# A change to a kernel

A Trainium2 kernel in raw Bass. Each change is traced through the code before it is run; then its result is given, and at the end why.

## The inputs

From the reference program:

~~~python
kernel_name = 'mk_xattn_ffn_d2_seqx_r8_5345d4'
~~~

The reference program's inputs, by name, type and shape:

~~~text
x: float32 [128, 64, 128]
ctx_1024: float32 [128, 64, 128]
L0_xattn_wq: float32 [128, 128]
L0_xattn_wk: float32 [128, 128]
L0_xattn_wv: float32 [128, 128]
L0_xattn_wo: float32 [128, 128]
L0_ffn_w1: float32 [512, 128]
L0_ffn_b1: float32 [512]
L0_ffn_w2: float32 [128, 512]
L0_ffn_b2: float32 [128]
L1_xattn_ln1_g: float32 [128]
L1_xattn_ln1_b: float32 [128]
L1_xattn_ln2_g: float32 [128]
L1_xattn_ln2_b: float32 [128]
L1_xattn_Wq: float32 [128, 1024]
L1_xattn_Wkv: float32 [128, 2048]
L1_xattn_Wo: float32 [1024, 128]
L1_ffn_Wg: float32 [128, 8]
L1_ffn_bg: float32 [8]
L1_ffn_W1: float32 [8, 128, 512]
L1_ffn_b1: float32 [8, 512]
L1_ffn_W2: float32 [8, 512, 128]
L1_ffn_b2: float32 [8, 128]
~~~

## The kernel

This version passes the check below. Parts that the changes do not touch are left out, as marked.

~~~python
import numpy as np
import concourse.bass as bass
from concourse import mybir
from contextlib import ExitStack
F32 = mybir.dt.float32
BF16 = mybir.dt.bfloat16
F16 = mybir.dt.float16
I32 = mybir.dt.int32
U32 = mybir.dt.uint32
ALU = mybir.AluOpType
ACT = mybir.ActivationFunctionType
AX = mybir.AxisListType
P = 128
BATCH, SEQ, D = 128, 64, 128
TILES = BATCH * SEQ // P
GT = 4
GROUPS = TILES // GT
# ... lines 18 to 21 left out
EXPERTS = 8
# ... lines 23 to 64 left out
    for part in range(3):
# ... lines 66 to 73 left out
def known(*values):
    return all(isinstance(v, int) for v in values)
# ... lines 76 to 83 left out
def wait(eng, sem, value):
    if not known(value) or value > 0:
        eng.wait_ge(sem, value)
# ... lines 87 to 92 left out
def load_weights(nc, s, dram):
    sem = s.sem
    w_const, w_l0, w_bit, w_attn, w_moe = [sem(n) for n in ("w_const", "w_l0", "w_bit", "w_attn", "w_moe")]
    s.w_moe = w_moe
    bit_abs, bit_sum, bit_q, bit_t, bit_tc = [sem(n) for n in ("bit_abs", "bit_sum", "bit_q", "bit_t", "bit_tc")]
    pr_t, pr_tc, pr_m, pr_mh, pr_mc = [sem(n) for n in ("prep_transposed", "prep_copied", "prep_fused", "prep_high", "prep_stored")]
    b1_t = sem("moe_b1_transposed")
    with ExitStack() as ctx:
        sb = lambda name, shape, dt=F32: ctx.enter_context(nc.sbuf_tensor(name, shape, dt))
# ... lines 102 to 115 left out
        def _(sp):
# ... lines 117 to 133 left out
            for u in range(2):
                for half in range(2):
                    of = "ln2" if half == u else "ln1"
                    rows = slice(64 * half, 64 * half + 64)
                    sp.dma_start(s.ln_g[rows, u, :], dram[f"L1_xattn_{of}_g"].partition_broadcast(64)).then_inc(w_l0, 16)
                    sp.dma_start(s.ln_b[rows, u, :], dram[f"L1_xattn_{of}_b"].partition_broadcast(64)).then_inc(w_l0, 16)
# ... lines 140 to 153 left out
        def _(dve):
# ... lines 155 to 159 left out
            dve.tensor_reduce(absum[:, 1:2], w2[:], AX.X, ALU.add, apply_absolute_value=True).then_inc(bit_abs, 1)
# ... lines 161 to 180 left out
            for n in range(8):
# ... lines 182 to 185 left out
                dve.tensor_tensor(to[:, 1, heads, :], src, to[:, 0, heads, :], ALU.subtract).then_inc(pr_mc, 1)
        @block.scalar
        def _(act):
            for n in range(8):
# ... lines 190 to 193 left out
                act.activation(to[:, 0, heads, :], src, ACT.Copy).then_inc(pr_mh, 1)
        @block.tensor
        def _(pe):
# ... lines 197 to 217 left out
            for n in range(8):
                if n >= 2:
                    pe.wait_ge(pr_mc, n - 1)
                for k in range(4):
                    h = 8 * (n % 4 // 2) + 2 * k + n % 2
                    rows = slice(64 * (h % 2), 64 * (h % 2) + 64)
# ... lines 224 to 226 left out
def first_layer(nc, s, dram):
    sem = s.sem
    x_loaded = [sem(f"a_x_loaded{n}") for n in range(2)]
    c_loaded = [sem(f"a_c_loaded{n}") for n in range(2)]
# ... lines 231 to 233 left out
    ma = {n: sem("a_" + n) for n in a_names.split()}
    mb = {n: sem("b_" + n) for n in b_names.split()}
    w_in, w_high, w_split = [sem(n) for n in ("moe_w_in", "moe_w_high", "moe_w_split")]
    with ExitStack() as ctx:
        sb = lambda name, shape, dt=F32: ctx.enter_context(nc.sbuf_tensor(name, shape, dt))
        cs = [sb(f"a_ctx{n}", [P, GT, D]) for n in range(2)]
        xn = [sb(f"a_xn{n}", [P, GT, D]) for n in range(2)]
# ... lines 241 to 250 left out
        rstd = sb("a_rstd", [P, GT])
# ... lines 252 to 294 left out
        LO, HI, LAST = 10, 14, GROUPS + 4
# ... lines 296 to 299 left out
        def _(sp):
# ... lines 301 to 303 left out
            for g in range(GROUPS):
# ... lines 305 to 307 left out
                sp.dma_start(s.xg(g), xv[:, bass.ts(g, GT), :]).then_inc(x_loaded[k], 16)
                sp.dma_start(cs[k][0:64, :, :], cv[1, :, bass.ts(g, GT), :]).then_inc(c_loaded[k], 16)
                sp.dma_start(cs[k][64:128, :, :], cv[0, :, bass.ts(g, GT), :]).then_inc(c_loaded[k], 16)
# ... lines 311 to 322 left out
        def _(pool):
            def norm(g, k):
# ... lines 325 to 331 left out
                pool.tensor_tensor(xn[k][:], xn[k][:], rep(rstd[:], 2, D), ALU.mult).then_inc(ma["xn"], 1)
            def spread(g, k):
                pool.wait_ge(ma["weights"], g + 1)
                wait(pool, ma["rows"], g - 1)
# ... lines 336 to 367 left out
            def add_bias(i, k, g):
                if at(i, k, -4):
                    pool.wait_ge(mb["q2"], at(i, k, -4)[0] + 1)
                pool.tensor_tensor(s.xg(g), s.xg(g), rep(s.bit_b2[:], 1, GT), ALU.add).then_inc(mb["xb2"], 1)
# ... lines 372 to 393 left out
            def step(i, k):
# ... lines 395 to 412 left out
        def _(dve):
# ... lines 414 to 427 left out
            def choose(g):
                if known(g):
                    dve.wait_ge(ma["top"], g + 1)
# ... lines 431 to 435 left out
                dve.tensor_tensor(ev[:], v8[:, :, 0:TOP], v8[:, :, 0:1].broadcast_to([P, NSEQ, TOP]), ALU.subtract).then_inc(ma["ev"], 1)
# ... lines 437 to 451 left out
            def add_mixed(g):
                dve.wait_ge(ma["out"], g + 1)
                dve.tensor_tensor(s.xg(g), s.xg(g), MIX[:].rearrange("p (j d) -> p j d", j=GT), ALU.add).then_inc(ma["x1"], 1)
# ... lines 455 to 461 left out
            def centre(g):
                dve.tensor_tensor(xc[:], s.xg(g), mv[:, :, 0:1].broadcast_to([P, GT, D]), ALU.subtract)
                dve.drain()
                dve.tensor_reduce(am[:], xc[:], AX.X, ALU.max, apply_absolute_value=True).then_inc(mb["amax"], 1)
# ... lines 466 to 481 left out
            def hidden(g, k, new):
                for j in range(GT):
                    if new and j == GT - 1:
                        dve.wait_ge(ma["top"], new[0] + 1)
                    dve.wait_ge(mb["gelu"], 4 * g + j + 1)
                    dve.tensor_reduce(am2[:, j:j + 1], ge[k][:, j, :], AX.X, ALU.max, apply_absolute_value=True).then_inc(mb["amax2"], 1)
# ... lines 488 to 518 left out
            def step(i, k):
# ... lines 520 to 560 left out
        def _(act):
# ... lines 562 to 570 left out
            def copy_spectrum(g, k, j):
                act.wait_ge(ma["spec"], 4 * g + j + 1)
                act.activation(spec[k][:, j, :, :], SP_B[j % 2][:, 0:3 * P].rearrange("p (a c) -> p a c", a=3), ACT.Copy).then_inc(ma["spec_copied"], 1)
            def copy_kk(g, h):
                act.wait_ge(ma["qk"], 2 * g + h + 1)
                wait(act, ma["prod"], 2 * g + h - 1)
                act.activation(kk[h][:], KK[:].rearrange("p (b c) -> p b c", b=4), ACT.Copy).then_inc(ma["kk_copied"], 1)
# ... lines 578 to 587 left out
            def step(i, k):
                new, old, b, done = at(i, k, 0), at(i, k, -1), at(i, k, -3), at(i, k, -4)
                if b:
# ... lines 591 to 593 left out
                    act.activation(qt[b[1]][:, GT * P:GT * P + P], PT[:, GT * P:GT * P + P], ACT.Copy).then_inc(mb["qt_copied"], 1)
# ... lines 595 to 618 left out
                if old:
                    act.wait_ge(ma["rows"], old[0] + 1)
                    wait(act, ma["mixed"], old[0])
                    act.activation(rows_sb[:].rearrange("p b r -> p (b r)"), MIX[:], ACT.Copy).then_inc(ma["rows_copied"], 1)
                if new:
                    act.wait_ge(ma["ct"], g + 1)
                    wait(act, ma["vt"], g)
                    act.activation(ct[:], CV[:], ACT.Copy).then_inc(ma["ct_copied"], 1)
# ... lines 627 to 634 left out
                if old:
                    act.wait_ge(ma["mixed"], old[0] + 1)
                    wait(act, ma["out"], old[0])
                    act.activation(mixed[:].rearrange("p b r -> p (b r)"), MIX[:], ACT.Copy).then_inc(ma["mixed_copied"], 1)
                if done:
                    copy_hidden(done[0], 0)
                if new:
                    act.wait_ge(ma["corr"], g + 1)
                    wait(act, ma["ev"], g)
                    act.activation(corr[:].rearrange("p b l -> p (b l)"), CORR[:], ACT.Copy).then_inc(ma["top"], 1)
# ... lines 645 to 648 left out
                if known(i) and 0 < 2 * i + k <= EXPERTS:
                    high_weights(2 * i + k - 1)
                if new:
                    act.wait_ge(ma["vt"], g + 1)
                    wait(act, ma["mixed"], g)
                    act.activation(vt[:], CV[:], ACT.Copy).then_inc(ma["vt_copied"], 1)
            walk(act, 0, LAST, 2, LO, HI, step)
        @block.tensor
        def _(pe):
# ... lines 658 to 669 left out
            def spectrum(i, k, g):
                pe.wait_ge(ma["xn"], g + 1)
# ... lines 672 to 674 left out
                for j in range(GT):
                    wait(pe, ma["spec_copied"], 4 * g + j - 1)
                    pe.matmul(SP_B[j % 2][:, 0:P], xn[k][:, j, :], s.dft_q, start=True, stop=True)
# ... lines 678 to 693 left out
            def spread_rows(g, k):
# ... lines 695 to 698 left out
                last.then_inc(ma["rows"], 1)
# ... lines 700 to 710 left out
            def mix_values(g):
                for j in range(GT):
                    for u in range(2):
                        col, b = P * j + 64 * (1 - u), 2 * j + u
                        for par in range(2):
                            half = slice(64 * par, 64 * par + 64)
                            last = pe.matmul(MIX[half, SEQ * b:SEQ * b + SEQ], vt[half, col:col + 64], rows_sb[half, b, :], start=True, stop=True)
                last.then_inc(ma["mixed"], 1)
            def correlate(g, k):
                pe.wait_ge(ma["prod"], 2 * g + 2)
                wait(pe, ma["top"], g)
# ... lines 722 to 730 left out
            def expand(i, k, g, p, j):
# ... lines 732 to 737 left out
                if known(g) and 4 * g + j == 0:
# ... lines 739 to 759 left out
            def step(i, k):
# ... lines 761 to 796 left out
                    contract(done[0], 1)
            walk(pe, 0, LAST, 2, LO, HI, step)
def cross_attention(nc, s, ctx_in, picks, tab):
    sem = s.sem
    c_loaded = [sem(f"c_ctx_loaded{n}") for n in range(4)]
    names = ("stats rstd kvn kv kvt kvt_copied g g_high g_copied s max exp rden pn pt pt_high pt_copied o o_high o_copied w x3")
# ... lines 803 to 809 stand in the diff
        parts = lambda name, shape: [sb(name + part, shape, F16) for part in ("high", "rest")]
        cs = [sb(f"c_rows{n}", [P, 2, D]) for n in range(4)]
        kv = [sb(f"c_kv{n}", [P, 2, D]) for n in range(4)]
        kvs = [sb(f"c_kv_parts{n}", [P, 2, 2, D], F16) for n in range(4)]
        kvt = [sb(f"c_kvT{n}", [P, 2, 4, 64], F16) for n in range(2)]
        gs = [parts(f"c_g{n}", [P, 2, HEADS1, SEQ]) for n in range(2)]
# ... lines 816 to 822 left out
        nmax = [sb(f"c_nmax{n}", [P, 4]) for n in range(4)]
        den = [sb(f"c_den{n}", [P, 4]) for n in range(4)]
        rden = [sb(f"c_rden{n}", [P, 4]) for n in range(4)]
        r_bn = sb("r_bn", [P, GT, 6])
        r_mv = sb("r_mv", [P, GT, 2])
# ... lines 828 to 834 stand in the diff
        eq = sb("r_eq", [P, 2, GT, EXPERTS])
        mask = sb("r_mask", [P, GT, EXPERTS], F16)
        picked = sb("r_picked", [P, EXPERTS])
# ... lines 838 to 845 stand in the diff
        tl = sb("r_tiles", [P, EXPERTS])
        cum = sb("r_cum", [P, EXPERTS])
        one8 = sb("r_one8", [P, EXPERTS])
# ... lines 849 to 855 stand in the diff
        KVB = KVR[:].bitcast(F16)
        LOGITS = RANKS = KVR[:, 0:GT * EXPERTS]
        cvw = ctx_in.rearrange("(t two) s d -> two t s d", two=2)
        def number(i, k, off, limit):
            v = 16 * i + k + off
            return None if known(i) and not 0 <= v < limit else (v, (k + off) % 16)
        def tile(i, k, off):
            if (k + off) % 4:
                return None
            v = 4 * i + (k + off) // 4
# ... lines 866 to 885 stand in the diff
                t = 4 * i + k
                if not (known(i) and i == 0):
                    sp.wait_ge(m["kvn"], t - 3)
                for half in range(2):
                    rows = slice(64 * half, 64 * half + 64)
                    sp.dma_start(cs[k][rows, 1 - half, :], cvw[1 - half, t, :, :]).then_inc(c_loaded[k], 16)
                    sp.dma_start(cs[k][rows, half, :], s.xg(i)[rows, k, :]).then_inc(c_loaded[k], 16)
            walk(sp, 0, TILES, 4, 4, TILES, step)
        @block.gpsimd
        def _(pool):
            def step(i, k):
                if n := number(i, k, AT_PN, CHUNKS):
# ... lines 898 to 900 left out
                if t := tile(i, k, AT_RSTD):
# ... lines 902 to 906 left out
                    pool.tensor_tensor(b[:], b[:], norm_add[:], ALU.add)
                    pool.drain()
                    pool.tensor_tensor(b[:], b[:], s.mhalf[:, 0:2], ALU.pow).then_inc(m["rstd"], 1)
                if t := tile(i, k, AT_KV):
                    v, r, _ = t
                    pool.wait_ge(m["kvn"], v + 1)
                    pool.tensor_tensor(kv[r][:], kv[r][:], s.ln_g[:], ALU.mult)
                    pool.drain()
                    wait(pool, m["o"], 4 * (v - 3))
                    pool.tensor_tensor(kvs[r][:, 0, :, :], kv[r][:], s.ln_b[:], ALU.add)
                    pool.drain()
# ... lines 918 to 944 stand in the diff
                pool.memset(norm_mul[rows_of, 1 - half:2 - half], 1.0)
                pool.memset(norm_add[rows_of, half:half + 1], EPS * EPS)
# ... lines 947 to 955 stand in the diff
                    dve.wait_ge(m["w"], 4 * v + 4)
                    dve.tensor_tensor(s.xg(g)[:, r, :], s.xg(g)[:, r, :], WB[:, 0:P], ALU.add).then_inc(m["x3"], 1)
                if n := number(i, k, AT_S, CHUNKS):
# ... lines 959 to 968 stand in the diff
                    v, r = n
                    dve.wait_ge(m["exp"], v + 1)
                    dve.reciprocal(rden[r % 4][:], den[r % 4][:]).then_inc(m["rden"], 1)
                if n := number(i, k, AT_G, CHUNKS):
                    v, r = n
                    hi, lo = [part[:, :, 4 * (r % 4):4 * (r % 4) + 4, :].rearrange("p a h c -> p a (h c)") for part in gs[r // 4 % 2]]
                    dve.wait_ge(m["g_high"], v + 1)
                    dve.scalar_tensor_tensor(lo, GB[r % 2][:].rearrange("p (a n) -> p a n", a=2), 0.125, hi,
                                             ALU.mult, ALU.subtract).then_inc(m["g_copied"], 1)
                if n := number(i, k, AT_PT, CHUNKS):
# ... lines 979 to 981 left out
                    dve.tensor_tensor(lo[:], PT[:], hi[:], ALU.subtract).then_inc(m["pt_copied"], 1)
                if n := number(i, k, AT_O, CHUNKS):
                    v, r = n
                    half, b = r % 2, r // 2 % 2
                    hi, lo = [part[:, 8 * half:8 * half + 8, 64 * b:64 * b + 64] for part in os_[r // 4 % 2]]
                    dve.wait_ge(m["o_high"], v + 1)
                    dve.tensor_tensor(lo, OB[:].rearrange("p (h c) -> p h c", h=8), hi, ALU.subtract).then_inc(m["o_copied"], 1)
# ... lines 989 to 996 left out
                if t := tile(i, k, AT_KVN):
                    v, r, g = t
                    a, b = mv[r % 2], rst[r % 2]
                    dve.wait_ge(m["rstd"], v + 1)
                    wait(dve, m["kv"], v - 3)
                    for n in range(2):
# ... lines 1003 to 1009 stand in the diff
                        for j in (2 * half, 2 * half + 1):
# ... lines 1011 to 1045 stand in the diff
            dve.memset(one8[:], 1.0)
            dve.memset(zero[:], 0.0)
            dve.drain()
            walk(dve, FIRST, LAST, 16, LO, HI, step)
            dve.drain()
            dve.nop().then_inc(mr["tot"], 1)
            dve.wait_ge(mr["base"], GROUPS + 1)
            dve.tensor_tensor(cnt[:], RANKS[:, 0:EXPERTS], s.region0, ALU.subtract)
            dve.drain()
            dve.tensor_scalar(cni[:], cnt[:], float(TSLOT - 1), None, ALU.add)
# ... lines 1056 to 1060 left out
            dve.tensor_tensor_scan(cum[:], one8[:], tl[:], 0.0, ALU.mult, ALU.add)
# ... lines 1062 to 1064 left out
            dve.tensor_reduce(te[:], late[:], AX.X, ALU.add)
# ... lines 1066 to 1068 left out
            dve.tensor_reduce(tx[:], late[:], AX.X, ALU.add)
            dve.drain()
            dve.tensor_tensor(tx[:], s.iota_t, tx[:], ALU.subtract)
            dve.tensor_scalar(tab[:, 0, :], te[:], float(EXPERTS - 1), None, ALU.min)
            dve.drain()
            dve.tensor_scalar(tx[:], tx[:], float(TSLOT), None, ALU.mult)
            dve.drain()
            dve.scalar_tensor_tensor(tab[:, 1, :], te[:], float(REGION), tx[:], ALU.mult, ALU.add)
            dve.drain()
        @block.scalar
        def _(act):
            def step(i, k):
                if n := number(i, k, AT_G, CHUNKS):
# ... lines 1082 to 1086 left out
                    act.activation(hi, GB[r % 2][:].rearrange("p (a n) -> p a n", a=2), ACT.Copy, scale=0.125).then_inc(m["g_high"], 1)
                if t := tile(i, k, AT_KVT):
# ... lines 1089 to 1091 left out
                    act.activation(kvt[r % 2][:].rearrange("p n a c -> p (n a c)"), KVB[:, 0:512], ACT.Copy).then_inc(m["kvt_copied"], 1)
                if n := number(i, k, AT_PT, CHUNKS):
# ... lines 1094 to 1096 left out
                    act.activation(ptc[r % 2][0][:], PT[:], ACT.Copy).then_inc(m["pt_high"], 1)
                if n := number(i, k, AT_O, CHUNKS):
                    v, r = n
                    half, b = r % 2, r // 2 % 2
# ... lines 1101 to 1105 left out
                    act.activation(os_[r // 4 % 2][0][:, 8 * half:8 * half + 8, 64 * b:64 * b + 64],
                                   OB[:].rearrange("p (h c) -> p h c", h=8), ACT.Copy).then_inc(m["o_high"], 1)
                if n := number(i, k, AT_S, CHUNKS):
                    v, r = n
                    act.wait_ge(m["max"], v + 1)
                    wait(act, m["pt"], v - 3)
                    for h in range(4):
# ... lines 1113 to 1127 stand in the diff
        def _(pe):
            def wait_rows(i, k):
                off = AT_KVT - (k + AT_KVT) % 4
                if t := tile(i, k, off):
                    pe.wait_ge(m["kvt_copied"], t[0] + 1)
            pe.wait_ge(s.w_moe, 32)
            def step(i, k):
                if t := tile(i, k, AT_KVT):
# ... lines 1136 to 1147 stand in the diff
                            last = pe.transpose(KVB[:, at:at + P], kvs[r][:, part, b, :], s.ident_h[:])
                    last.then_inc(m["kvt"], 1)
                if n := number(i, k, AT_G, CHUNKS):
                    v, r = n
                    t = r // 4 % 2
                    if r % 4 == 0:
                        pe.wait_ge(m["kvt_copied"], 4 * i + (k + AT_G) // 4 + 1)
                    wait(pe, m["g_copied"], v - 1)
                    for h in range(4):
                        last = parts_product(pe, GB[r % 2][:].rearrange("p (a h c) -> p h a c", a=2, h=4)[:, h, :, :],
                                             [s.qk[:, part, 4 * (r % 4) + h, :] for part in range(2)], [kvt[t][:, part, 0:4:3, :] for part in range(2)])
                    last.then_inc(m["g"], 1)
                if n := number(i, k, AT_S, CHUNKS):
                    v, r = n
                    half, b, t = r % 2, r // 2 % 2, r // 4 % 2
                    pe.wait_ge(m["g_copied"], v + 2 if r % 4 == 0 else v - r % 4 + 4)
                    wait(pe, m["exp"], v - 1)
                    for h in range(4):
                        at = 8 * half + 2 * h
                        last = parts_product(pe, SB[r % 2][:, P * h:P * h + P], [part[:, b, at:at + 2, :] for part in gs[t]],
                                             [kvt[t][:, part, 2 * b:2 * b + 2, :] for part in range(2)])
                    last.then_inc(m["s"], 1)
                if n := number(i, k, AT_PT, CHUNKS):
# ... lines 1171 to 1176 left out
                if n := number(i, k, AT_O, CHUNKS):
# ... lines 1178 to 1180 left out
                    parts_product(pe, OB[:], [kvs[r // 4][:, part, r // 2 % 2, :] for part in range(2)], [part[:] for part in ptc[r % 2]]).then_inc(m["o"], 1)
                if n := number(i, k, AT_W, CHUNKS):
                    v, r = n
                    if r % 4 == 0:
                        wait(pe, m["x3"], 4 * i + (k + AT_W) // 4)
                        pe.wait_ge(m["o_copied"], v + 3)
                    if r % 4 == 2:
                        pe.wait_ge(m["o_copied"], v + 2)
                    for h in range(4 * (r % 4), 4 * (r % 4) + 4):
# ... lines 1190 to 1209 stand in the diff
                    pe.matmul(RANKS, tri[:], mask[:], start=True, stop=False)
                    for j in range(1, GT):
                        pe.matmul(RANKS[:, EXPERTS * j:], ones[:], rep(mask[:, j - 1, :], 1, GT - j), start=False, stop=False)
                    pe.matmul(RANKS, ones[:], rep(crun[:], 1, GT), start=False, stop=True).then_inc(mr["base"], 1)
            walk(pe, FIRST, LAST, 16, LO, HI, step)
            pe.wait_ge(mr["tot"], 1)
            pe.matmul(RANKS[:, 0:EXPERTS], ones[:], crun[:], start=True, stop=True).then_inc(mr["base"], 1)
TSLOT = 256
# ... lines 1218 to 1220 left out
XROWS = EXPERTS * REGION + 8 * TSLOT
ROW = 2 * D + 2
FILL = 8
def attend_and_route(nc, s, ctx_in, out):
    sem = s.sem
    names = "x_t xt2 h gelu h_high h_split y y_done exp scaled combined stored"
    m = {n: sem("d_" + n) for n in names.split()}
    x_in = [sem(f"d_x_in{n}") for n in range(XBUF)]
    y_out = [sem(f"d_y_out{n}") for n in range(YBUF)]
    z_in = [sem(f"d_z_in{n}") for n in range(4)]
    with ExitStack() as ctx:
        sb = lambda name, shape, dt=F32: ctx.enter_context(nc.sbuf_tensor(name, shape, dt))
        picks = sb("d_picks", [P, TILES, EXPERTS])
        gate = sb("d_gate", [P, TILES, 2])
        tab = sb("d_table", [P, 2, 72], I32)
# ... lines 1236 to 1242 left out
def apply_experts(nc, s, m, x_in, y_out, sb, wts, tab, picks, gate):
    xr = [sb(f"e_rows{n}", [P, 2, ROW], F16) for n in range(XBUF)]
    xt = [sb(f"e_xT{n}", [P, 2, TSLOT], F16) for n in range(2)]
    hf = [sb(f"e_h{n}", [P, KB, TSLOT]) for n in range(2)]
    hs = [[sb(f"e_hs{n}{part}", [P, KB, TSLOT], F16) for part in ("high", "rest")] for n in range(2)]
    ys = [sb(f"e_y{n}", [P, 2, D]) for n in range(YBUF)]
    total = sb("e_total", [P, TILES])
    HB, YB = s.pb[0:4], s.pb[4:6]
    XTB = [s.pb[6][:].bitcast(F16), s.pb[7][:].bitcast(F16)]
    with nc.Block() as block:
        @block.sync
        def _(sp):
            for t in range(NTILE):
# ... lines 1256 to 1261 left out
                sp.dma_start(xr[q][:], s.xs[bass.ds(row, TSLOT), :].rearrange("(h p) w -> p h w", p=P)).then_inc(x_in[q], 16)
        @block.gpsimd
        def _(pool):
            for t in range(NTILE):
                pool.wait_ge(m["y_done"], t + 1)
                for h in range(2):
                    pool.indirect_dma_start(s.z, bass.IndirectOffsetOnAxis(ap=xr[t % XBUF][:, h, 2 * D:ROW].bitcast(U32), axis=0), ys[t % YBUF][:, h, :], None,
# ... lines 1269 to 1272 left out
        def _(dve):
            def spread(t):
# ... lines 1275 to 1277 left out
                dve.tensor_copy(xt[t % 2][:].rearrange("p a c -> p (a c)"), XTB[t % 2][:, 0:2 * TSLOT]).then_inc(m["xt2"], 1)
            def split(t):
# ... lines 1280 to 1283 left out
                dve.tensor_tensor(lo[:, 0:2, :], hf[t % 2][:, 0:2, :], hi[:, 0:2, :], ALU.subtract)
# ... lines 1285 to 1287 left out
                dve.tensor_tensor(lo[:, 2:4, :], hf[t % 2][:, 2:4, :], hi[:, 2:4, :], ALU.subtract).then_inc(m["h_split"], 1)
            def finish(t):
# ... lines 1290 to 1293 left out
                dve.tensor_tensor(ys[t % YBUF][:], YB[t % 2][:, 0:2 * D].rearrange("p (h d) -> p h d", h=2),
                                  s.moe_b2[:, bass.ds(e, 1), :].broadcast_to([P, 2, D]), ALU.add).then_inc(m["y_done"], 1)
            def gates():
                dve.wait_ge(m["exp"], 1)
                dve.tensor_reduce(total[:], picks[:], AX.X, ALU.add)
# ... lines 1299 to 1303 left out
                dve.tensor_reduce(total[:], gate[:], AX.X, ALU.add)
                dve.drain()
                dve.tensor_scalar(total[:], total[:], 1e-8, None, ALU.add)
# ... lines 1307 to 1321 left out
        def _(act):
            act.activation(picks[:], picks[:], ACT.Exp).then_inc(m["exp"], 1)
            for t in range(NTILE):
# ... lines 1325 to 1327 left out
                for b in range(KB):
                    act.wait_ge(m["h"], 4 * t + b + 1)
                    act.activation(hf[t % 2][:, b, :], HB[b][:, 0:TSLOT], ACT.Gelu_apprx_tanh, bias=s.moe_b1[:, bass.ds(e * KB + b, 1)]).then_inc(m["gelu"], 1)
                    if b == 1:
# ... lines 1332 to 1334 left out
                        act.activation(hs[t % 2][0][:, 0:2, :], hf[t % 2][:, 0:2, :], ACT.Copy).then_inc(m["h_high"], 1)
        @block.tensor
        def _(pe):
            def turn(t):
# ... lines 1339 to 1341 left out
                for part in range(2):
                    for h in range(2):
                        at = TSLOT * part + P * h
                        last = pe.transpose(XTB[t % 2][:, at:at + P], xr[t % XBUF][:, h, D * part:D * part + D], s.ident_h[:])
                last.then_inc(m["x_t"], 1)
            def first(t, e):
                pe.wait_ge(m["xt2"], t + 1)
                x = [xt[t % 2][:, part, :] for part in range(2)]
                for b in range(KB):
                    if t:
                        pe.wait_ge(m["gelu"], 4 * (t - 1) + b + 1)
                    w = [wts[:, part, bass.ds(e * FF + P * b, P)] for part in range(2)]
                    parts_product(pe, HB[b][:, 0:TSLOT], w, x).then_inc(m["h"], 1)
            def second(t, e):
# ... lines 1356 to 1358 left out
                for h in range(2):
                    for b in range(KB):
                        w = [wts[:, 2 + part, bass.ds(e * FF + P * b, P)] for part in range(2)]
                        last = parts_product(pe, YB[t % 2][:, P * h:P * h + P], [part[:, b, P * h:P * h + P] for part in hs[t % 2]], w, b == 0, b == KB - 1)
# ... lines 1363 to 1374 left out
def combine(nc, s, m, z_in, sb, gate, out):
    zt = [sb(f"f_z{n}", [P, GT, 2, D]) for n in range(4)]
    share = [sb(f"f_share{n}", [P, GT, D]) for n in range(2)]
    ov = out.rearrange("(t two) s d -> (two s) t d", two=2)
    zv = s.z.rearrange("(p t k) d -> p t k d", k=2, p=P)
    with nc.Block() as block:
        @block.sync
        def _(sp):
            for g in range(GROUPS):
# ... lines 1384 to 1386 left out
                for half in range(2):
                    at = GT * g + 2 * half
                    sp.dma_start(zt[q][:, 2 * half:2 * half + 2, :, :], zv[:, at:at + 2, :, :]).then_inc(z_in[q], 16)
        @block.scalar
        def _(act):
# ... lines 1392 to 1394 left out
            for g in range(GROUPS):
# ... lines 1396 to 1398 left out
                for j in range(GT):
                    last = act.activation(share[g % 2][:, j, :], zt[g % 4][:, j, 1, :], ACT.Copy, scale=gate[:, GT * g + j, 1:2])
# ... lines 1401 to 1403 left out
            store(GROUPS - 1)
            act.wait_ge(m["stored"], 16 * GROUPS)
        @block.vector
        def _(dve):
            for g in range(GROUPS):
                dve.wait_ge(z_in[g % 4], 32 * (g // 4 + 1))
                for j in range(GT):
                    dve.scalar_tensor_tensor(s.xg(g)[:, j, :], zt[g % 4][:, j, 0, :], gate[:, GT * g + j, 0:1], s.xg(g)[:, j, :], ALU.mult, ALU.add)
                dve.drain()
                dve.wait_ge(m["scaled"], g + 1)
                dve.tensor_tensor(s.xg(g), s.xg(g), share[g % 2][:], ALU.add).then_inc(m["combined"], 1)
def build(nc, dram, out):
    s = Shared()
    with ExitStack() as ctx:
        def sb(name, shape, dt=F32):
            return ctx.enter_context(nc.sbuf_tensor(name, shape, dt))
        s.sem = lambda name: ctx.enter_context(nc.semaphore(name))
# ... lines 1421 to 1430 left out
        s.tri, s.ones, s.dst_rows = c[:, C_TRI:C_TRI + P], c[:, C_ONE:C_ONE + P], c[:, C_DST:C_DST + 2 * TILES]
        s.iota_t, s.region0, s.count0 = c[:, C_IT:C_IT + 72], c[:, C_R0:C_R0 + 8], c[:, C_N0:C_N0 + 8]
        s.xs = nc.dram_tensor("moe_slots", (XROWS, ROW), F16, kind="Internal").ap()
# ... lines 1434 to 1436 left out
        s.slots_filled = s.sem("slots_filled")
# ... lines 1438 to 1479 left out
~~~

## The check

Each version is built for the chip and then run in the instruction-level simulator with its race detector on. The run must end, and the outputs must be finite and agree with the reference within bounds. A version can fail by a data race, a semaphore race, a deadlock, NaN or inf, wrong values, a read of memory that it has not written, or a refusal by the build. The simulator fills memory that was never written with NaN and refuses most reads of bytes that still belong to an earlier tile. The race detector takes semaphore waits and drains, with what follows from them, as order. Queue order serves between TensorE's matmuls and transposes, except in the row-tile case below; on another engine it does not order a compute instruction's write after an earlier compute instruction's read, whatever the distance. It also counts as data races, when nothing orders them, two engines on one PSUM bank and 32-partition quadrant, reads included; two matmuls from different row tiles of one tiling mode into one bank and quadrant; and two Pool instructions in which different Q7 cores both read or both write the same 16 partitions, the cores being counted from each operand's start partition. A wait on an engine's compute instruction covers its earlier compute instructions. Most reads of SBUF or PSUM bytes last written under another tensor's name are refused, padding included.

## Change 1, to the kernel above

~~~diff
--- before.py
+++ after.py
@@ -803,7 +803,7 @@
     m = {n: sem("c_" + n) for n in names.split()}
     route_names = ("stats rstd xn row_high row_done xt xt_copied logits logits_read exp mask base base_read pos tot")
     mr = {n: sem("r_" + n) for n in route_names.split()}
-    scattered = sem("r_scattered")
+    scattered, scattered_late = sem("r_scattered"), sem("r_scattered_late")
     CHUNKS = 4 * TILES
     with ExitStack() as ctx:
         sb = lambda name, shape, dt=F32: ctx.enter_context(nc.sbuf_tensor(name, shape, dt))
@@ -828,7 +828,7 @@
         r_rstd = sb("r_rstd", [P, GT])
         r_xn = sb("r_xn", [P, GT, D])
         r_xt = sb("r_xT", [P, GT * P])
-        rows = sb("r_rows", [P, 2, GT, ROW], F16)
+        rows = [sb(f"r_rows{n}", [P, 2, GT, ROW], F16) for n in range(3)]
         lg = sb("r_logits", [P, GT, EXPERTS])
         v8 = sb("r_top8", [P, GT, EXPERTS])
         ix = sb("r_idx8", [P, GT, EXPERTS], U32)
@@ -838,8 +838,8 @@
         crun = sb("r_count", [P, EXPERTS], F16)
         tri, ones = sb("r_tri", [P, P], F16), sb("r_ones", [P, P], F16)
         pk = sb("r_pick", [P, 2, GT, EXPERTS])
-        pf = sb("r_posf", [P, 2, GT])
-        pos = sb("r_pos", [P, 2, GT], U32)
+        pf = [sb(f"r_posf{n}", [P, 2, GT]) for n in range(3)]
+        pos = [sb(f"r_pos{n}", [P, 2, GT], U32) for n in range(3)]
         zero = sb("r_zero", [P, 2, GT])
         cnt = sb("r_cnt", [P, EXPERTS])
         cni = sb("r_cnti", [P, EXPERTS], I32)
@@ -849,7 +849,7 @@
         late = sb("r_ge", [P, 72, EXPERTS])
         te = sb("r_te", [P, 72])
         tx = sb("r_tx", [P, 72])
-        dest = rows[:, :, :, 2 * D:ROW].bitcast(I32).rearrange("p k j w -> p k (j w)")
+        dest = [b[:, :, :, 2 * D:ROW].bitcast(I32).rearrange("p k j w -> p k (j w)") for b in rows]
         block = ctx.enter_context(nc.Block())
         GB, SB = s.pb[0:2], s.pb[2:4]
         PT, OB, KVR, WB = s.pb[4:8]
@@ -866,20 +866,38 @@
             return None if known(i) and not 0 <= v < TILES else (v, (k + off) // 4 % 4, i + (k + off) // 16)
         AT_STATS, AT_RSTD, AT_KVN, AT_KV, AT_KVT, AT_G, AT_S, AT_PN, AT_PT, AT_O, AT_W, AT_X3 = 15, 14, 12, 11, 7, 6, 3, 2, 0, -1, -5, -9
         ROUTE_STATS = 15
-        ROUTE_RSTD, ROUTE_XN, ROUTE_XT, ROUTE_LOGITS, ROUTE_TOP, ROUTE_INDEX, ROUTE_MASK = 28, (31, 32), 34, 38, 39, 42, 43
-        ROUTE_HIGH, ROUTE_LOW, ROUTE_STEP, ROUTE_BASE, ROUTE_POS = 44, 45, 45, 46, 47
-        ROUTE_SCATTER = (48, 50, 51, 52, 54, 55, 56, 58)
-        FIRST, LO, HI, LAST = -15, 64, 240, CHUNKS + 43
+        ROUTE = dict(rstd=28, xn0=31, xn1=32, xt=34, logits=38, top=39, index=42, mask=43, high=44, low=45, step=45, base=46, pos=47,
+                     s0=48, s1=50, s2=51, s3=52, s4=54, s5=55, s6=56, s7=58)
+        LATE = {12: dict(s0=240, s1=242, s2=243, s3=244, s4=245, s5=246, s6=247, s7=248),
+                13: dict(logits=243, top=244, index=245, mask=246, high=246, low=247, step=None, base=247, pos=248,
+                         s0=249, s1=250, s2=250, s3=251, s4=252, s5=252, s6=253, s7=254),
+                14: dict(rstd=247, xn0=249, xn1=249, xt=250, logits=251, top=252, index=253, mask=253, high=251, low=252, step=None,
+                         base=254, pos=255, s0=255, s1=256, s2=256, s3=257, s4=257, s5=258, s6=258, s7=259),
+                15: dict(rstd=262, xn0=263, xn1=263, xt=264, logits=265, top=266, index=267, mask=268, high=264, low=265, step=264,
+                         base=269, pos=270, s0=271, s1=271, s2=271, s3=271, s4=271, s5=271, s6=271, s7=271)}
+        LATE_STATS = {58: 245, 59: 246, 60: 251, 61: 255, 62: 259, 63: 262}
+        FIRST, LO, HI, LAST = -15, 64, 240, 272
         def group(i, k, at):
             if (k - at) % 16:
                 return None
             g = i + (k - at) // 16
             return None if known(i) and not 0 <= g < GROUPS else g
-        def part(i, k):
-            for j, at in enumerate(ROUTE_SCATTER):
-                if (g := group(i, k, at)) is not None:
-                    return g, j
+        def route(i, k, name):
+            if not known(i):
+                return group(i, k, ROUTE[name])
+            for g in range(GROUPS):
+                if LATE.get(g, {}).get(name, 16 * g + ROUTE[name]) == 16 * i + k:
+                    return g
             return None
+        def measured(i, k):
+            if not known(i):
+                return tile(i, k, -ROUTE_STATS)
+            for v in range(TILES):
+                if LATE_STATS.get(v, 4 * v + ROUTE_STATS) == 16 * i + k:
+                    return v, v % 4, v // 4
+            return None
+        def buffer(g):
+            return g - 12 if known(g) and g in (13, 14) else 0
         @block.sync
         def _(sp):
             def step(i, k):
@@ -918,27 +936,31 @@
                     pool.tensor_tensor(kv[r][:], kv[r][:], s.ln_b[:], ALU.add)
                     pool.drain()
                     pool.tensor_tensor(kvs[r][:, 1, :, :], kv[r][:], kvs[r][:, 0, :, :], ALU.subtract).then_inc(m["kv"], 1)
-                if (g := group(i, k, ROUTE_RSTD)) is not None:
+                if (g := route(i, k, "rstd")) is not None:
                     pool.wait_ge(mr["stats"], GT * (g + 1))
                     pool.tensor_tensor(r_rstd[:], r_mv[:, :, 1], s.eps[:, 0:GT], ALU.add)
                     pool.drain()
                     pool.tensor_tensor(r_rstd[:], r_rstd[:], s.mhalf[:, 0:GT], ALU.pow).then_inc(mr["rstd"], 1)
-                if (g := group(i, k, ROUTE_LOW)) is not None:
+                if (g := route(i, k, "low")) is not None:
+                    n = buffer(g)
                     pool.wait_ge(mr["row_high"], g + 1)
                     for c in range(2):
-                        last = pool.tensor_tensor(rows[:, c, :, D:2 * D], r_xn[:], rows[:, c, :, 0:D], ALU.subtract)
+                        last = pool.tensor_tensor(rows[n][:, c, :, D:2 * D], r_xn[:], rows[n][:, c, :, 0:D], ALU.subtract)
                     last.then_inc(mr["row_done"], 1)
-                if n := part(i, k):
-                    g, j = n
-                    if j == 0:
-                        pool.wait_ge(mr["pos"], g + 1)
-                        pool.tensor_tensor(pf[:], pf[:], zero[:], ALU.add)
-                        pool.drain()
-                        pool.tensor_copy(pos[:], pf[:])
-                        pool.drain()
-                    c, j = j // GT, j % GT
-                    pool.indirect_dma_start(s.xs, bass.IndirectOffsetOnAxis(ap=pos[:, c, j:j + 1], axis=0),
-                                            rows[:, c, j, :], None).then_inc(scattered, 16)
+                for j in range(2 * GT):
+                    if (g := route(i, k, f"s{j}")) is not None:
+                        scatter(g, j)
+            def scatter(g, j):
+                n = buffer(g)
+                if j == 0:
+                    pool.wait_ge(mr["pos"], g + 1)
+                    pool.tensor_tensor(pf[n][:], pf[n][:], zero[:], ALU.add)
+                    pool.drain()
+                    pool.tensor_copy(pos[n][:], pf[n][:])
+                    pool.drain()
+                c, j = j // GT, j % GT
+                pool.indirect_dma_start(s.xs, bass.IndirectOffsetOnAxis(ap=pos[n][:, c, j:j + 1], axis=0),
+                                        rows[n][:, c, j, :], None).then_inc(scattered_late if known(g) and g > 12 else scattered, 16)
             for half in range(2):
                 rows_of = slice(64 * half, 64 * half + 64)
                 pool.memset(norm_mul[rows_of, half:half + 1], 1.0 + EPS)
@@ -947,9 +969,12 @@
                 pool.memset(norm_add[rows_of, 1 - half:2 - half], EPS)
             pool.drain()
             walk(pool, FIRST, LAST, 16, LO, HI, step)
-            pool.wait_ge(scattered, 128 * GROUPS)
+            pool.wait_ge(scattered, 128 * 13)
+            pool.wait_ge(scattered_late, 128 * 3)
         @block.vector
         def _(dve):
+            def place(n, g):
+                dve.tensor_scalar(dest[n], s.dst_rows.rearrange("p (k t) -> p k t", k=2)[:, :, GT * g:GT * g + GT], 0.0, None, ALU.add)
             def step(i, k):
                 if t := tile(i, k, AT_X3):
                     v, r, g = t
@@ -959,10 +984,10 @@
                     v, r = n
                     dve.wait_ge(m["s"], v + 1)
                     dve.tensor_reduce(nmax[r % 4][:], SB[r % 2][:].rearrange("p (h c) -> p h c", h=4), AX.X, ALU.max, negate=True).then_inc(m["max"], 1)
-                if (g := group(i, k, ROUTE_TOP)) is not None:
+                if (g := route(i, k, "top")) is not None:
                     dve.wait_ge(mr["logits"], g + 1)
                     dve.tensor_tensor(lg[:], LOGITS.rearrange("p (j e) -> p j e", j=GT), rep(s.moe_bg[:], 1, GT), ALU.add).then_inc(mr["logits_read"], 1)
-                if (g := group(i, k, ROUTE_POS)) is not None:
+                if (g := route(i, k, "pos")) is not None:
                     dve.wait_ge(mr["base"], g + 1)
                     dve.tensor_tensor(pk[:], eq[:], rep(RANKS.rearrange("p (j e) -> p j e", j=GT), 1, 2), ALU.mult).then_inc(mr["base_read"], 1)
                 if n := number(i, k, AT_PN, CHUNKS):
@@ -1003,7 +1028,7 @@
                         last = dve.tensor_scalar(kv[r][:, n, :], cs[r][:, n, :], a[:, n, 0:1], b[:, n:n + 1], ALU.subtract, ALU.mult)
                     last.then_inc(m["kvn"], 1)
                 for half in range(2):
-                    if (g := group(i, k, ROUTE_XN[half])) is not None:
+                    if (g := route(i, k, f"xn{half}")) is not None:
                         if half == 0:
                             dve.wait_ge(mr["rstd"], g + 1)
                             wait(dve, mr["row_done"], g)
@@ -1011,35 +1036,41 @@
                             last = dve.tensor_scalar(r_xn[:, j, :], s.xg(g)[:, j, :], r_mv[:, j, 0:1], r_rstd[:, j:j + 1], ALU.subtract, ALU.mult)
                         if half == 1:
                             last.then_inc(mr["xn"], 1)
-                if t := tile(i, k, -ROUTE_STATS):
+                if t := measured(i, k):
                     v, r, g = t
                     dve.bn_stats(r_bn[:, r, :], s.xg(g)[:, r, :])
                     dve.drain()
                     dve.bn_aggr(r_mv[:, r, :], r_bn[:, r, :]).then_inc(mr["stats"], 1)
-                if (g := group(i, k, ROUTE_INDEX)) is not None:
+                if (g := route(i, k, "index")) is not None:
                     dve.drain()
                     for j in range(GT):
                         dve.max_index(ix[:, j, :], v8[:, j, :], lg[:, j, :])
                     dve.tensor_tensor(picks[:, bass.ts(g, GT), :], v8[:], v8[:, :, 0:1].broadcast_to([P, GT, EXPERTS]), ALU.subtract)
-                if (g := group(i, k, ROUTE_MASK)) is not None:
+                if (g := route(i, k, "mask")) is not None:
                     dve.drain()
                     for c in range(2):
                         dve.tensor_tensor(eq[:, c, :, :], rep(s.iota_8, 1, GT), ix[:, :, c:c + 1].broadcast_to([P, GT, EXPERTS]), ALU.is_equal)
                     dve.drain()
                     dve.tensor_tensor(mask[:], eq[:, 0, :, :], eq[:, 1, :, :], ALU.add).then_inc(mr["mask"], 1)
-                if (g := group(i, k, ROUTE_STEP)) is not None:
-                    wait(dve, scattered, 128 * g)
-                    dve.tensor_scalar(dest, dest, 2 * GT, None, ALU.add)
-                if (g := group(i, k, ROUTE_TOP)) is not None:
+                if (g := route(i, k, "step")) is not None:
+                    if known(g) and g == GROUPS - 1:
+                        dve.wait_ge(scattered, 128 * 13)
+                        place(0, g)
+                    else:
+                        wait(dve, scattered, 128 * g)
+                        dve.tensor_scalar(dest[0], dest[0], 2 * GT, None, ALU.add)
+                if (g := route(i, k, "top")) is not None:
                     dve.drain()
                     for j in range(GT):
                         dve.max(v8[:, j, :], lg[:, j, :])
-                if (g := group(i, k, ROUTE_POS)) is not None:
+                if (g := route(i, k, "pos")) is not None:
                     dve.tensor_reduce(picked[:], mask[:].rearrange("p j e -> p e j"), AX.X, ALU.add)
                     dve.drain()
-                    dve.tensor_reduce(pf[:], pk[:], AX.X, ALU.add).then_inc(mr["pos"], 1)
+                    dve.tensor_reduce(pf[buffer(g)][:], pk[:], AX.X, ALU.add).then_inc(mr["pos"], 1)
                     dve.tensor_tensor(crun[:], crun[:], picked[:], ALU.add)
-            dve.tensor_scalar(dest, s.dst_rows.rearrange("p (k t) -> p k t", k=2)[:, :, 0:GT], float(-2 * GT), None, ALU.add)
+            dve.tensor_scalar(dest[0], s.dst_rows.rearrange("p (k t) -> p k t", k=2)[:, :, 0:GT], float(-2 * GT), None, ALU.add)
+            place(1, 13)
+            place(2, 14)
             dve.tensor_copy(crun[:], s.count0)
             dve.tensor_copy(tri[:], s.tri)
             dve.tensor_copy(ones[:], s.ones)
@@ -1113,15 +1144,18 @@
                         last = act.activation(pr[r % 4][:, h, :], SB[r % 2][:, P * h:P * h + P], ACT.Exp, bias=nmax[r % 4][:, h:h + 1],
                                               accum_out=den[r % 4][:, h:h + 1])
                     last.then_inc(m["exp"], 1)
-                if (g := group(i, k, ROUTE_XT)) is not None:
+                if (g := route(i, k, "xt")) is not None:
                     act.wait_ge(mr["xt"], g + 1)
                     wait(act, mr["logits"], g)
                     act.activation(r_xt[:], KVR[:], ACT.Copy).then_inc(mr["xt_copied"], 1)
-                if (g := group(i, k, ROUTE_HIGH)) is not None:
+                if (g := route(i, k, "high")) is not None:
                     act.wait_ge(mr["xn"], g + 1)
-                    wait(act, scattered, 128 * g)
+                    if known(g) and g == GROUPS - 1:
+                        act.wait_ge(scattered, 128 * 13)
+                    elif buffer(g) == 0:
+                        wait(act, scattered, 128 * g)
                     for c in range(2):
-                        last = act.activation(rows[:, c, :, 0:D], r_xn[:], ACT.Copy)
+                        last = act.activation(rows[buffer(g)][:, c, :, 0:D], r_xn[:], ACT.Copy)
                     last.then_inc(mr["row_high"], 1)
             walk(act, FIRST, LAST, 16, LO, HI, step)
         @block.tensor
@@ -1136,12 +1170,14 @@
                     v, r, _ = t
                     pe.wait_ge(m["kv"], v + 1)
                     wait(pe, m["kvt_copied"], v)
-                    if (g := group(i, k, ROUTE_TOP + 2)) is not None:
+                    if (g := group(i, k, ROUTE["top"] + 2)) is not None:
                         pe.wait_ge(mr["logits_read"], g + 1)
-                    if (g := group(i, k, ROUTE_POS + 2)) is not None:
+                    if (g := group(i, k, ROUTE["pos"] + 2)) is not None:
                         pe.wait_ge(mr["base_read"], g + 1)
-                    if (g := group(i, k, ROUTE_XT + 3)) is not None:
+                    if (g := group(i, k, ROUTE["xt"] + 3)) is not None:
                         pe.wait_ge(mr["xt_copied"], g + 1)
+                    if known(v) and v == TILES - 1:
+                        pe.wait_ge(mr["logits_read"], 14)
                     for part in range(2):
                         for b in range(2):
                             at = 2 * P * part + P * b
@@ -1190,20 +1226,20 @@
                         last = parts_product(pe, WB[:, 0:P], [part[:, h, :] for part in os_[r // 4 % 2]], [s.vo[:, part, h, :] for part in range(2)],
                                              h == 0, h == HEADS1 - 1)
                     last.then_inc(m["w"], 1)
-                if (g := group(i, k, ROUTE_XT)) is not None:
+                if (g := route(i, k, "xt")) is not None:
                     pe.wait_ge(mr["xn"], g + 1)
                     wait_rows(i, k)
-                    wait(pe, mr["base_read"], g - 1 if ROUTE_XT + 16 < ROUTE_POS else g)
+                    wait(pe, mr["base_read"], g)
                     for j in range(GT):
                         last = pe.transpose(KVR[:, P * j:P * j + P], r_xn[:, j, :], s.ident)
                     last.then_inc(mr["xt"], 1)
-                if (g := group(i, k, ROUTE_LOGITS)) is not None:
+                if (g := route(i, k, "logits")) is not None:
                     pe.wait_ge(mr["xt_copied"], g + 1)
                     wait_rows(i, k)
                     for j in range(GT):
                         last = pe.matmul(LOGITS[:, EXPERTS * j:EXPERTS * j + EXPERTS], r_xt[:, P * j:P * j + P], s.moe_wg[:], start=True, stop=True)
                     last.then_inc(mr["logits"], 1)
-                if (g := group(i, k, ROUTE_BASE)) is not None:
+                if (g := route(i, k, "base")) is not None:
                     pe.wait_ge(mr["mask"], g + 1)
                     pe.wait_ge(mr["logits_read"], g + 1)
                     wait_rows(i, k)
~~~

### Trace

Step 1. The hunks, in order.
- Semaphore `scattered_late` is added.
- `rows`, `pf` and `pos` become three buffers each, and `dest` becomes a list.
- `ROUTE`, `LATE`, `LATE_STATS`, `route`, `measured` and `buffer` replace the fixed offsets. `LAST` goes from 299 to 272.
- Pool: rstd, low and scatter go through `route`, with buffers, and the final waits are 128*13 and 128*3.
- DVE: top, pos, xn, stats, index, mask and step are retimed, and `place` writes `dest`.
- ACT: xt and high are retimed, and the waits on `scattered` change.
- PE: `logits_read` 14 is added before the last kvt, and xt, logits and base are retimed.

Step 2. Does the tail lose or repeat an event? With T = 16i + k, the dynamic part covers 64..239. Group 12 reaches pos at 47+192 = 239, and its scatters are at 240..248. Group 13 has rstd 236, xn0 239, xn1 240 and xt 242 by default, then logits 243. All overrides lie at 240 or above, and no overridden event has a default below 240. The last event is s7 of group 15 at 271, and `LAST` 299 used to hold event 298, so 272 holds 271. `step=None` never equals a number, so groups 13 and 14 have no step. Their `dest` comes from `place(1, 13)` and `place(2, 14)`. The event set is complete.

Step 3. Semaphore counts. Groups 0..12 add 13*8*16 = 1664 = 128*13 to `scattered`. Groups 13..15 add 384 = 128*3 to `scattered_late`. The waits for 1664 at T=264 cannot be met by later groups, because those use the other semaphore. At group 12, DVE's step waits for 1536 before `mr["pos"]` releases the scatters of group 12, and Pool's low waits for `row_high`, which follows ACT's wait. No mixed increments are found.

Step 4. Buffer reuse. Group 15 returns to `rows[0]`. ACT waits `scattered` 1664, Pool's low waits `row_high`, and DVE's `place(0, g)` waits 1664. `pf[0]` is written at 270, after that wait. `pos[0]` is written after `mr["pos"]` 16, so after it too. Buffers 1 and 2 serve one group each. Their bytes are D high, D rest and two for `dest`, all written before s0. The drains in `scatter` for j == 0 complete Pool's low before the DMA. Reuse is closed.

Step 5. The KVR bank in the tail:
- kvt62 at 241 waits `base_read` 13.
- xt13 at 242 waits `kvt_copied` 63 and `base_read` 13.
- logits13 at 243 waits `xt_copied` 14, and DVE reads at 244.
- kvt63 at 245 has the added `pe.wait_ge(mr["logits_read"], 14)`.
- base13 at 247 waits `mask` 14, and `wait_rows` gives v=63, so `kvt_copied` 64.
- xt14 at 250 waits `base_read` 14. `wait_rows` gives v=64 and nothing, but 64 was already waited for.
- logits14 is at 251, DVE reads at 252, and base14 at 254 waits `logits_read` 15.
- xt15 at 264 waits `base_read` 15.

A PE write beside an ACT or DVE read of one bank would be a collision, but each pair here is ordered.

Step 6. `r_xn`, `r_mv`, `r_rstd`. xn14 at 249 waits `row_done` 14. That follows `row_high`, which in ACT's order follows its wait on `xt`, so PE's transposes are done. Stats 56 at 239 writes `r_mv[:, 0]` after xn0 read it in the same step, with the drain before `bn_aggr`. Stats 60 at 251 likewise follows xn at 249. Pool's rstd14 at 247 waits `stats` 60, which follows xn13. These are closed.

Step 7. `mask`, `eq`, `pk`, `v8`, `lg`. Mask 14 at 253 rewrites `eq`, which pos13 read at 248, and two drains run at 253 first. `lg` at 252 follows `max_index` at 245 with the drains of 246 between. `crun` from 248 is read by base14 after `mask` 15. These are ordered.

Step 8. Waits in a circle? rstd14 (Pool 247) needs stats59 (DVE 246). xn14 (249) needs low13 (Pool 247), which needs high13 (ACT 246). s0 of group 14 at 255 waits pos at DVE 255, and DVE needs nothing later from Pool. Each wait points to the same or an earlier step, so no cycle shows.

Step 9. Does each retimed statistic read a finished x3? x3 of tile v is written on DVE at T = 4v+9: `dve.tensor_tensor(s.xg(g)[:, r, :], ..., WB[:, 0:P], ALU.add)`. The reader `dve.bn_stats(r_bn[:, r, :], s.xg(g)[:, r, :])` has its drain only after itself. By the old timing 4v+15, the next tile's `m["w"]` wait at 4v+13 covered x3, since PE's W of tile v+1 waits `m["x3"]` v+1. The last tile, read at 267, had index14's drain at 266.

Step 10. The new times in turn:
- v=58: x3 241, stats 245. The `w` wait of tile 59 at 245 covers it.
- v=59: x3 245, stats 246. The drain in stats 58 at 245 lies between.
- v=60: x3 249, stats 251. `max` of chunk 252 follows x3, ACT's exp waits for it, and DVE waits `exp` 253 at 250. Covered.
- v=61: x3 253, stats 255. The index and mask drains at 253 cover it.
- v=62: x3 257, stats 259.

Step 11. What runs on DVE from 257 to 259? AT_S ends at 252, PN at 253, PT at 255, O at 256, G at 249 and KVN at 240. Routing has pos14 at 255 and then nothing before stats 62. So x3 of tile 62 and its `bn_stats` are neighbours with no drain and no wait. v=63 is the same: x3 at 261, stats at 262, nothing between. The x3 block is printed to its end and has no drain. Lines 989 to 996 are left out, and the printed lines do not show an unconditional drain there.

Step 12. Is queue order enough? The Trainium skill's VectorE page says that the pipeline flush does not make a same-engine read-after-write safe: without a semaphore or an intervening op, the tail of the written tile is read stale. The race detector takes waits and drains as order. The code elsewhere drains between such pairs, for instance after the `xc` write in `centre`.

Step 13. Space: two extra `rows` buffers add 2*4128 = 8256 bytes per partition. The total cannot be formed from the printed lines.

Step 14. Weighing: semaphores, buffers and the KVR bank hold. The moved reads of tiles 62 and 63 lost the following tile's wait and the later drain respectively. A data race on `s.xg(15)`, first met at stats 62, is the forecast. The remaining doubt is a drain in the unseen lines.

Verdict before the run: it fails with a data race (chance of passing: 24 in 100).

### Result

The version failed with a data race.

~~~text
RaceCondition: Single-core race (core 0)
READ(x) without proper synchronization with prior op WRITE(x) which is DVE instruction #3281, but this READ is only synchronized with DVE instructions through #3277.
Prior Instruction I-8679 : DVE TensorTensor wait:S[c_w]>=252 out=[dt.float32@x_set+7936:[[8192, 128], [1, 128]]] in=[dt.float32@x_set+7936:[[8192, 128], [1, 128]], dt.float32@bank7_set:[[512, 128], [1, 128]]] op=AluOpType.add  update:S[c_x3]++1
Current Instruction I-8680 : DVE BNStats out=[dt.float32@r_bn_set+12:[[24, 128], [1, 6]]] in=[dt.float32@x_set+7936:[[8192, 128], [1, 128]]] 
~~~

## Trying a fix

Step 11 names this pair: x_set+7936 is tile 62 (62·128), I-8679 its x3 add, write #3281, I-8680 the neighbouring `bn_stats`, covered only through #3277. `LATE_STATS` caused it, for tile 63 too. A drain before the retimed reads must supply the order.

~~~diff
--- before.py
+++ after.py
@@ -1039,4 +1039,6 @@
                 if t := measured(i, k):
                     v, r, g = t
+                    if known(v) and v in LATE_STATS:
+                        dve.drain()
                     dve.bn_stats(r_bn[:, r, :], s.xg(g)[:, r, :])
                     dve.drain()
~~~

The drain completes each x3 add before the statistics read it, tile 63 included, and keeps every retimed step. It changes no semaphore count, adds no wait on another engine and takes no space. A second fault could still hide after step 259, in group 15's return to `rows[0]` or its KVR accesses, but the waits on `scattered` 1664, `row_done` 15, `base_read` 15 and `logits_read` 16 order those. Passing is likely. Chance of passing: 88 in 100.

The patched version passed the check.

The patched version passed, so the check found no fault that the drain leaves open; it was not run on a chip. The drain cures tile 62's missing order and serves tile 63 in the same way. It also runs for tiles 58 to 61, whose reads step 10 found covered and which the failing run got past, so it orders more than needed there. No retimed step is given up. No run tested tile 63's drain alone.

## Why change 1 failed

The check takes waits and drains as order, and the message shows that the VectorE queue alone does not order this read after the write. Before the change, tile 62's statistics came at 263. At 261 the `m["w"]` wait for tile 63 covered its x3, because PE's W of that tile waits for `m["x3"]` 63.

The Trainium skill's VectorE page reports stale tails measured on trn2 for consecutive ops, so a chip would likely be harmed too.

The trace in hindsight. The forecast was right, and step 11 decided it. Step 11's number "KVN at 240" is right: `AT_KVN` is 12, so tile 63 falls at 4·63−12 = 240. The finding does not depend on it.

Step 11 also leaned on lines left out between the O block and the KVN block. The message settles that doubt for tile 62: no drain or wait there covers the add. Tile 63 was named too; the failing run stopped before reaching it, and the patched version puts the same drain before its read.

To carry over. When a change moves a read closer to a write on the same engine's queue, TensorE apart, list which later wait or neighbouring drain used to cover that write, and check for each moved entry, the last ones above all, that one still lies between.
